# A change to a kernel

A Trainium2 kernel in raw Bass. Each change is traced through the code before it is run; then its result is given, and at the end why.

## The inputs

The reference program's inputs, by name, type and shape:

~~~text
x: float32 [16, 256, 256]
ctx_1024: float32 [16, 120, 256]
g_xattn: float32 [1]
g_ffn: float32 [1]
L0_xattn_pe: float32 [512, 64]
L0_xattn_W_in: float32 [256, 256]
L0_xattn_b_in: float32 [256]
L0_xattn_g_ln: float32 [256]
L0_xattn_beta_ln: float32 [256]
L0_xattn_Wp1: float32 [64, 320]
L0_xattn_bp1: float32 [320]
L0_xattn_Wp2: float32 [320, 256]
L0_xattn_bp2: float32 [256]
L0_xattn_a: float32 [1]
L0_xattn_g1: float32 [256]
L0_xattn_be1: float32 [256]
L0_xattn_W1a: float32 [256, 512]
L0_xattn_b1a: float32 [512]
L0_xattn_W1b: float32 [512, 256]
L0_xattn_b1b: float32 [256]
L0_xattn_g2: float32 [256]
L0_xattn_be2: float32 [256]
L0_xattn_W2a: float32 [256, 512]
L0_xattn_b2a: float32 [512]
L0_xattn_W2b: float32 [512, 256]
L0_xattn_b2b: float32 [256]
L0_ffn_Wm: float32 [256, 256]
L0_ffn_bm: float32 [256]
L0_ffn_expert_emb: float32 [32, 16]
L0_ffn_W1: float32 [16, 32, 128]
L0_ffn_b1: float32 [16, 128]
L0_ffn_W2: float32 [16, 128, 32]
L0_ffn_b2: float32 [16, 32]
L0_ffn_Wo: float32 [256, 256]
L0_ffn_bo: float32 [256]
~~~

## The kernel

This version passes the check below. Parts that the changes do not touch are left out, as marked.

~~~python
from contextlib import ExitStack
import numpy as np
import concourse.bass as bass
from concourse import mybir
ALU = mybir.AluOpType
ACT = mybir.ActivationFunctionType
AX = mybir.AxisListType
F32 = mybir.dt.float32
F16 = mybir.dt.float16
NB = 8
NC = 32
CH = 8
L = 316
K1 = 30
W = 256 + K1
# ... lines 16 to 72 left out
def flamingo_kernel(nc, xd, ctxT, peT, wp1, wp2, win, w1a, w1b, w2a, w2b, wm, wo,
                    ew1, ew2, eb, cols, rows, ident, ramp, tvec, ones, out):
    with ExitStack() as ctx:
# ... lines 76 to 80 left out
        DC = sb("DC", 8192)
        RA = sb("RA", 16384)
# ... lines 83 to 112 left out
        Z = RA[:, 8192:12288].bitcast(F16).rearrange("p (s j l b) -> p s j l b", s=2, j=128, l=2)
        ZS = RA[:, 12288:14336].bitcast(F16).rearrange("p (j x) -> p j x", j=128)
        zf = DC[:, 4096:8192]
        zst, zmv, zr = SM[:, 16:112], SM[:, 112:144], SM[:, 144:160]
        zn4 = DC[:, 0:4096].rearrange("p (s j b) -> p s j b", s=2, b=16)
# ... lines 118 to 191 left out
        s_zx = [sem(f"s_zx{u}") for u in range(4)]
# ... lines 193 to 199 left out
        a_zh, a_w2h, a_wm, a_wo, a_eb, a_ew = (sem("a_" + n) for n in ("zh", "w2h", "wm", "wo", "eb", "ew"))
# ... lines 201 to 206 left out
        v_zl, v_dc, v_rc, v_rho = (sem("v_" + n) for n in ("zl", "dc", "rc", "rho"))
# ... lines 208 to 210 left out
        v_out, v_gate, v_sum, v_max, v_rd, v_rt = (sem("v_" + n) for n in ("out", "gate", "sum", "max", "rd", "rt"))
# ... lines 212 to 234 left out
            return (v_gate, b + 1) if b < 3 else (g_gate, b - 2)
        def summed(n):
            b, g, e = iteration(n)
            return (g_ac, 15 * (n // 16) + e) if e else (v_mul, n + 1)
        def ew_mixed():
            return v_ew, 2
        def sync_program(sp):
            def load_x(key, b):
                where, there, _ = x_place(b) if key == 0 else (XS[b % 2], l_x[1][b % 2], 0)
                sp.dma_start(where.rearrange("p (t n) -> p t n", t=4),
                             xd[512 * b:512 * b + 512, :].rearrange("(t p) n -> p t n", p=128)).then_inc(there, 16)
            def load_T(c):
                if c < TR:
                    sp.wait_ge(s_wp, 64)
                else:
                    sp.wait_ge(p_conv, c - TR + 1)
                for r in range(2):
                    for a in range(2):
                        p0 = 64 * r + K1 * a
                        src = bass.AP(tensor=wpd, offset=(256 * a + 128 * r + 4 * c) * 2 * L, ap=[[1, K1], [L, CH], [1, W]])
                        sp.dma_start(slot(c)[p0:p0 + K1, :, :, :].rearrange("p q i n -> p (q i) n"), src).then_inc(l_T[c % TR], 16)
            def by_part(w):
                return w.rearrange("(k p) n -> p k n", p=128)
            def load_context(p):
                part = lambda x: x.rearrange("p (k n) -> p k n", k=2)[:, :, 512 * p:512 * p + 512]
                sp.dma_start(part(DC[:, 0:4096]), part(ctxT)).then_inc(l_c[p], 16)
            sp.dma_start(RA[0:64, 0:512], peT).then_inc(l_h, 16)
            sp.dma_start(RA[0:64, 512:832], wp1).then_inc(l_h, 16)
            sp.dma_start(CV[:, :], cols).then_inc(l_cv, 16)
            load_x(0, 0)
            sp.dma_start(RA[:, 832:1344], by_part(wp2[0:256, :])).then_inc(l_h2, 16)
            sp.dma_start(RA[0:64, 1344:1600], wp2[256:320, :]).then_inc(l_h2, 16)
            sp.dma_start(RA[:, 1600:2112], tvec).then_inc(l_h2, 16)
            sp.dma_start(XR[:, 7168:8192], by_part(win)).then_inc(l_z, 16)
            sp.dma_start(RZ[:, :], rows[:, 0:768]).then_inc(l_z, 16)
            load_context(0)
            sp.dma_start(ID[:, :], ident).then_inc(l_id, 16)
            load_context(1)
            sp.dma_start(XR[:, 0:1024], by_part(w1a)).then_inc(l_w1a, 16)
            sp.dma_start(RVS, rows[0:33, 768:1280]).then_inc(l_rv, 16)
            load_context(2)
            load_context(3)
            load_x(0, 1)
            sp.dma_start(XR[:, 1024:2048], by_part(w1b)).then_inc(l_w1, 16)
            for i, h in enumerate("hl"):
                sp.wait_ge(v_whs, i + 1)
                for a in range(2):
                    sp.dma_start(wpd.ap()[a, :, i, :].rearrange("(k p) n -> p k n", k=2),
                                 whs[h][:, :, a, :]).then_inc(s_wp, 16)
            load_x(0, 3)
            sp.wait_ge(v_nm, 1)
            load_x(0, 2)
            for c in range(TR):
                load_T(c)
            sp.wait_ge(v_nm, 2)
            load_x(0, 4)
            sp.dma_start(WMS, by_part(wm)).then_inc(l_w2, 16)
            sp.dma_start(WOS, by_part(wo)).then_inc(l_w2, 16)
            sp.dma_start(XR[:, 4096:5120], by_part(w2a)).then_inc(l_w2, 16)
            sp.dma_start(XR[:, 5120:6144], by_part(w2b)).then_inc(l_w2, 16)
            sp.wait_ge(p_ctx, 4)
            sp.dma_start(XR[0:98, 6144:8192], ew1).then_inc(l_w2, 16)
# ... lines 297 to 306 stand in the diff
                    load_x(0, 5 if s == 2 else 6)
                if s == 4:
                    swap_context(0)
                for c in chunks(s):
                    if c + TR < NC:
                        load_T(c + TR)
                    if c < 3:
                        swap_context(c + 1)
                    if c == 3:
                        sp.wait_ge(v_nm, 6)
                        load_x(0, 7)
                if s == NB - 1:
                    for b in range(2):
                        sp.wait_ge(v_nm, 8 - b)
                        load_x(1, b)
            sp.wait_ge(p_conv, NC)
            sp.wait_ge(v_out, NB)
            sp.dma_start(TS[96:98, :, :], ones.rearrange("p (h n) -> p h n", h=8)).then_inc(l_one, 16)
            sp.wait_ge(p_flip, NC)
            sp.dma_start(EW2[:, :], ew2).then_inc(l_w3, 16)
            sp.dma_start(RMP[:, :], ramp).then_inc(l_w3, 16)
            def spread_heads(b):
                ht = heads_of(b)
                sp.wait_ge(v_hl, 2 * b + 2)
                for q in range(4):
                    sp.dma_start(TS[64:96, q:8:4, 512 * b:512 * b + 512],
                                 ht["l"][32 * q:32 * q + 32, :].rearrange("p (g n) -> p g n", g=2)).then_inc(s_tl[b], 16)
                sp.wait_ge(*heads_high(b, 1))
                for q in range(4):
                    for r in range(2):
                        sp.dma_start(TS[32 * r:32 * r + 32, q:8:4, 512 * b:512 * b + 512],
                                     ht["h"][32 * q:32 * q + 32, :].rearrange("p (g n) -> p g n", g=2)).then_inc(s_ts[b], 16)
            for s in range(NB):
                if s >= 1 and s + 1 < NB:
                    sp.wait_ge(v_out, 8 + s)
                    load_x(1, s + 1)
                if s >= 2:
                    spread_heads(s - 2)
            def keep_weights(b):
                sp.wait_ge(v_wt, b + 1)
                sp.dma_start(wtd.ap()[b, :, :], weighed(b)).then_inc(s_wt[b], 16)
            def spread_weights(m):
                b, g, e = iteration(2 * m)
                if m >= 4:
                    sp.wait_ge(v_mul, 2 * m - 6)
                if e == 0 and g == 0:
                    sp.wait_ge(s_wt[b], 16)
                for q in range(4):
                    src = bass.AP(tensor=wtd, offset=(128 * b + 32 * q + 16 * g + e) * 512, ap=[[0, 32], [512, 2], [1, 512]])
                    sp.dma_start(WB[m % 4][32 * q:32 * q + 32, :].rearrange("p (e n) -> p e n", e=2), src).then_inc(l_wb[m % 4], 16)
            def store(b, u):
                sp.wait_ge(v_fin, 4 * b + 2 * u + 2)
                r0 = 512 * b + 256 * u
                sp.dma_start(out[r0:r0 + 256, :].rearrange("(t p) n -> p t n", p=128),
                             OB[u].rearrange("p (t n) -> p t n", t=2)).then_inc(s_out[u], 16)
            keep_weights(0)
            for m in range(4):
                if m == 2:
                    sp.wait_ge(p_l2, 16)
                spread_weights(m)
            spread_heads(6)
            for n in range(0, N, 2):
# ... lines 369 to 380 left out
        def tensor_program(pe):
# ... lines 382 to 424 left out
            def turn(t, src):
                for k in range(2):
                    if t in late_turns:
                        bank = pt("turn", t, k)
                        pe.wait_ge(a_silu, 4 * (8 + late_turns.index(t) + 2) + k + 1)
                    elif t >= NB:
                        bank = take_pt("turn", t, k)
                    else:
                        bank = pt("turn", t, k)
                        if t:
                            pe.wait_ge(a_silu, 4 * (t - 1) + k + (1 if t < 5 else 3))
                        else:
                            pe.wait_ge(v_tap, 2)
                    for i in range(4):
                        a = pe.transpose(bank[:, 128 * i:128 * i + 128], src[:, 256 * i + 128 * k:256 * i + 128 * k + 128], ID[:, :])
                    a.then_inc(p_turn, 1)
            def affine_bias(u, p):
                for k in range(2):
                    w = XR[:, 4096 * u + 512 * k:4096 * u + 512 * k + 512].rearrange("p (n c i) -> p n c i", n=4, c=4)
                    for c in range(4):
                        m = pe.matmul(p[32 * c:32 * c + 1, :].rearrange("p (n i) -> p n i", n=4), col((C_BE1, C_BE2)[u] + k),
                                      w[:, :, c, :], start=(k == 0), stop=(k == 1))
                m.then_inc(p_be, 1)
            def layer1(j, t, w):
                pe.wait_ge(v_lo, 2 * t + 2)
                xt = XT[t % 2]
                for n in range(4):
                    pa = PA[:, 512 * n:512 * n + 512]
                    if j == 0 and n % 2 == 0:
                        pe.wait_ge(v_ctx, 3 + n // 2)
                    if j == 3 and n == 2:
                        pe.wait_ge(v_be, 2)
                    if j and (n > 1 or j >= NB):
                        pe.wait_ge(a_silu, 4 * (j - 1) + n + 1)
                    if 5 <= j < NB and n == 0:
                        pe.wait_ge(a_co, UPTO[j - (j < 7)])
                    for i, (k, (a, b)) in enumerate((k, ab) for k in range(2) for ab in THREE):
                        m = pe.matmul(pa, w[a][:, 512 * k + 128 * n:512 * k + 128 * n + 128], xt[b][:, 512 * k:512 * k + 512],
                                      start=(i == 0), stop=(i == 5))
                    m.then_inc(p_l1, 1)
            def layer2(j, w, halfway=None):
                o = [PB[:, 256 * t:256 * t + 256] for t in range(4)]
                bias = BR[:, 256 * (j // NB):256 * (j // NB) + 256].unsqueeze(1).broadcast_to([128, 2, 256])
                for h in range(2):
                    pe.matmul(PB[:, 512 * h:512 * h + 512].rearrange("p (t n) -> p t n", t=2), ON[:, 0:128], bias,
                              start=True, stop=False)
                for k in range(4):
                    if k == 2 and halfway:
                        halfway()
                    pe.wait_ge(g_slo, 4 * j + k + 1)
                    for t in range(4):
                        for a, b in THREE:
                            m = pe.matmul(o[t], S[b][:, 512 * k + 128 * t:512 * k + 128 * t + 128],
                                          w[a][:, 1024 + 256 * k:1024 + 256 * k + 256],
                                          start=False, stop=(k == 3 and t % 2 == 1 and a + b == THREE[2]))
                m.then_inc(p_l2, 1)
            def conv(c, s):
                t = slot(c)
                if c >= 2:
                    pe.wait_ge(a_co, c - 1)
                if c >= 8 and c % 8 == 0:
                    pe.wait_ge(v_dc, c)
                if c % 8 == 1:
                    pe.wait_ge(a_silu, 4 * s + (2 if s < 7 else -2))
                if c == 0:
# ... lines 490 to 497 stand in the diff
                        for q in range(4):
                            j = 4 * c + q
                            z = Z[p0:p1, 0, j, :, :].rearrange("p l b -> p (l b)") if r == k2 else ZS[p0:p1, j, :]
                            a = pe.matmul(CS[c % 2][32 * q:32 * q + m, r, :], z[:, 0:m],
                                          t[p0:p1, q, i, K1 * k2:K1 * k2 + 256], start=(x == 0), stop=(x == 3))
                a.then_inc(p_conv, 1)
            def flip(c, s):
                if c >= 2:
                    pe.wait_ge(v_dc, c - 1)
                if c % 8 == 0:
                    pe.wait_ge(v_out, s)
                pe.wait_ge(a_co, c + 1)
                for h in range(2):
                    f = (CL if last(c) else CF[c % 2])[:, h, :].rearrange("p (q r x) -> p q r x", q=4, r=2)
                    for r in range(2):
                        m = pe.transpose(f[:, :, r, :], CO[c % 2][:, 256 * r + 128 * h:256 * r + 128 * h + 128], ID[:, :])
                m.then_inc(p_flip, 1)
            def convs(s):
                for c in chunks(s):
                    if turn_ahead(c):
                        first_turn(turn_ahead(c))
                    conv(c, s)
                    if c % 8:
                        flip(c - 1, s)
                    if last(c):
                        flip(c, s)
            def gated_turn(b):
                pe.wait_ge(a_n2, b + 1)
                turn(turn2(b), XN)
            def first_gated():
                gated_turn(0)
            def third_turn(b):
                pe.wait_ge(*((a_n3, b + 1) if b < 7 else (v_n3, 1)))
                turn(turn3(b), WSP[:, 1024 * b:1024 * b + 1024])
            def first_turn(t):
                pe.wait_ge(v_nm, t + 1)
                turn(t, XN0[t % 3])
            def heads(b):
                t = turn3(b)
                xt = XT[t % 2]
                pe.wait_ge(v_lo, 2 * t + 2)
                for g in range(2):
                    bank = take_pt("head", b, g)
                    for i, (k, (a, bb)) in enumerate((k, ab) for k in range(2) for ab in THREE):
                        m = pe.matmul(bank, WM[a][:, 256 * k + 128 * g:256 * k + 128 * g + 128], xt[bb][:, 512 * k:512 * k + 512],
                                      start=(i == 0), stop=(i == 5))
                    m.then_inc(p_head, 1)
            def logits(b, p):
                ht = heads_of(b)
                pe.wait_ge(*heads_high(b, 1))
                pe.wait_ge(v_hl, 2 * b + 2)
                for t in range(4):
                    for g in range(2):
                        for j, (a, bb) in enumerate(THREE):
                            m = pe.matmul(p[:, 128 * t:128 * t + 128].rearrange("p (q g e) -> p q g e", q=4, g=2)[:, :, g, :],
                                          ht[bb][:, 512 * g + 128 * t:512 * g + 128 * t + 128], EB[a][:, :],
                                          start=(j == 0), stop=(j == 2))
                m.then_inc(p_lg, 1)
            def weights_turned(b, bank):
                pe.wait_ge(v_rt, 14 * b + 14)
                for t in range(4):
# ... lines 559 to 578 left out
            for s in range(1, NB + 1):
# ... lines 580 to 592 left out
                else:
                    pe.wait_ge(v_out, s - 1)
# ... lines 595 to 601 left out
            for s in range(NB):
                if s >= 1:
                    pe.wait_ge(v_out, 8 + s - 1)
# ... lines 605 to 612 left out
                if s >= 3:
                    if s == 3:
                        pe.wait_ge(v_eb, 1)
                    pe.wait_ge(v_out, 8 + s)
# ... lines 617 to 623 left out
            def up(k):
# ... lines 625 to 628 left out
                elif k >= 2:
# ... lines 630 to 696 left out
            pe.wait_ge(v_out, 15)
# ... lines 698 to 701 left out
            for n in range(N + 1):
                if n == HEADS6:
                    heads(6)
                    pe.wait_ge(v_out, 16)
# ... lines 706 to 730 left out
        def vector_program(ve):
            def split_lo(w, hi, lo, done, scale=SC):
                ve.scalar_tensor_tensor(out=lo, in0=w, scalar=scale, in1=hi, op0=ALU.mult, op1=ALU.subtract).then_inc(done, 1)
# ... lines 734 to 739 left out
            def turn_lo(t):
                for k in range(2):
# ... lines 742 to 746 left out
                    ve.tensor_tensor(lo, pt("turn", t, k), hi, ALU.subtract).then_inc(v_lo, 1)
# ... lines 748 to 771 left out
            def apply(src, dst, mv, rs, done):
                for t in range(4):
                    a = ve.tensor_scalar(dst[:, 256 * t:256 * t + 256], src[:, 256 * t:256 * t + 256],
                                         mv[:, 2 * t:2 * t + 1], rs[:, t:t + 1], ALU.subtract, ALU.mult)
# ... lines 776 to 782 left out
            def first_norm(b):
                o = 160 + 48 * (b % 3)
                mv, rs = SM[:, o + 24:o + 32], SM[:, o + 32:o + 40]
                x, there, count = x_place(b)
                ve.wait_ge(there, count)
                norm_stats(b, x)
                norm_aggr(b)
                ve.wait_ge(v_ag, b + 1)
                ve.tensor_scalar(rs[:, 0:4], mv[:, 1:8:2], EPS, None, ALU.add)
                ve.tensor_scalar(rs[:, 4:8], mv[:, 1:8:2], 1.0 + EPS, EPS * EPS, ALU.mult, ALU.add).then_inc(v_ep, 1)
# ... lines 793 to 817 left out
            def third_stats(b):
                i = norm3(b)
                ve.wait_ge(v_out, 9 + b)
# ... lines 821 to 824 left out
            def heads_hi(b):
                ht = heads_of(b)
                for g in range(2):
                    ve.wait_ge(p_head, 2 * b + g + 1)
                    ve.tensor_scalar(ht["h"][:, 512 * g:512 * g + 512], pt("head", b, g), col(C_BM + g), None,
                                     ALU.add).then_inc(v_hh, 1)
            def last_norm(t):
                sm, mv, rs = place(norm3(7))
                if t == 0:
                    ve.wait_ge(g_pow, norm3(7) + 1)
                c0 = 1024 * 7 + 256 * t
                a = ve.tensor_scalar(WSP[:, c0:c0 + 256], XR[:, c0:c0 + 256], mv[:, 2 * t:2 * t + 1], rs[:, t:t + 1],
                                     ALU.subtract, ALU.mult)
                if t == 3:
                    a.then_inc(v_n3, 1)
            def heads_lo(b):
                ht = heads_of(b)
                for g in range(2):
                    ve.wait_ge(*heads_high(b, g))
                    ve.scalar_tensor_tensor(out=ht["l"][:, 512 * g:512 * g + 512], in0=pt("head", b, g), scalar=col(C_BM + g),
                                            in1=ht["h"][:, 512 * g:512 * g + 512], op0=ALU.add,
                                            op1=ALU.subtract).then_inc(v_hl, 1)
            def taps(d):
                ve.wait_ge(p_tap, d + 1)
                if d == 0:
                    ve.wait_ge(a_wnd, 1)
                    ve.wait_ge(g_zero, 1)
                for a in range(2):
                    m = ve.scalar_tensor_tensor(
                        out=whf[:, d, a, 59 + a:315 + a], in0=PB[:, 512 * d + a:512 * d + 512:2],
                        scalar=CV[:, C_BP2 + d:C_BP2 + d + 1], in1=wnd[:, a:512:2], op0=ALU.add, op1=ALU.mult)
                m.then_inc(v_tap, 1)
            def context(p):
                q0 = 2 * (p % 2)
                ve.wait_ge(p_ctx, p + 1)
                ve.tensor_tensor(
                    zf[:, 1024 * p:1024 * p + 1024].rearrange("p (b n) -> p b n", b=4),
                    PA[:, 512 * q0:512 * q0 + 1024].rearrange("p (b n) -> p b n", b=4),
                    row(R_BIN).unsqueeze(1).broadcast_to([128, 4, 256]), ALU.add).then_inc(v_ctx, 1)
            def context_stats(p):
                ve.wait_ge(v_ctx, p + 1)
                for b in range(4):
                    bb = 4 * p + b
                    a = ve.bn_stats(zst[:, 6 * bb:6 * bb + 6], zf[:, 256 * bb:256 * bb + 256])
                a.then_inc(v_zst, 1)
            def context_part(i0, i1):
                for i in range(i0, i1):
                    bb = i % 16
                    x = zf[:, 256 * bb:256 * bb + 256]
                    if i == 16:
                        ve.wait_ge(v_zg, 1)
                        ve.wait_ge(g_zpow, 1)
                    if i < 16:
                        a = ve.scalar_tensor_tensor(out=x, in0=x, scalar=zmv[:, 2 * bb:2 * bb + 1], in1=row(R_GLN),
                                                    op0=ALU.subtract, op1=ALU.mult)
                    else:
                        a = ve.scalar_tensor_tensor(
                            out=zn4[:, :, :, bb].rearrange("p s j -> p j s"), in0=x.rearrange("p (j s) -> p j s", s=2),
                            scalar=zr[:, bb:bb + 1], in1=row(R_BLN).rearrange("p (j s) -> p j s", s=2),
                            op0=ALU.mult, op1=ALU.add)
                    if bb == 15:
# ... lines 886 to 900 stand in the diff
                    ve.wait_ge(v_w1l, 3)
                    ve.wait_ge(p_be, 1)
                elif b in (4, 5):
                    ve.wait_ge(v_w2l, 3)
                    ve.wait_ge(p_be, 2)
                elif b in (6, 7):
# ... lines 907 to 917 stand in the diff
                ve.wait_ge(v_dc, NC)
                ve.tensor_tensor(xr, xr, DC[:, 1024 * b:1024 * b + 1024], ALU.mult).then_inc(v_gate, 1)
            def second_sum(b):
                xs = XS[b % 2]
                ve.wait_ge(l_x[1][b % 2], 16 * (b // 2 + 1))
                ve.scalar_tensor_tensor(out=xs, in0=XR[:, 1024 * b:1024 * b + 1024], scalar=GXS, in1=xs,
                                        op0=ALU.mult, op1=ALU.add).then_inc(v_sum, 1)
            def second_out(b):
                ve.wait_ge(p_l2, 9 + b)
                ve.wait_ge(v_sum, b + 1)
                ve.scalar_tensor_tensor(out=XR[:, 1024 * b:1024 * b + 1024], in0=PB[:, :], scalar=GXS, in1=XS[b % 2],
                                        op0=ALU.mult, op1=ALU.add).then_inc(v_out, 1)
            def g16(ap):
                return ap.rearrange("p (a e) -> p a e", e=16)
            def b16(ap):
                return ap.unsqueeze(2).broadcast_to([128, 32, 16])
            def less_max(b, p):
                ve.wait_ge(p_lg, b + 1)
                ve.tensor_reduce(rm0, g16(p), AX.X, ALU.max).then_inc(v_max, 1)
                ve.wait_ge(v_max, b + 1)
                ve.wait_ge(s_tl[b], 64)
                ve.tensor_tensor(g16(ranked(b)), g16(p), b16(rm0), ALU.subtract).then_inc(v_rd, 1)
            def route(b, i):
                v, RD, RX = 14 * b, ranked(b), weighed(b)
                if i == 0:
                    ve.wait_ge(v_rd, b + 1)
                    if b:
                        ve.wait_ge(v_rt, v)
                    else:
                        ve.wait_ge(l_w3, 32)
                    m = ve.scalar_tensor_tensor(out=RQ, in0=RD, scalar=0.0, in1=RMP[:, :], op0=ALU.is_equal, op1=ALU.mult)
                elif i == 1:
                    ve.wait_ge(v_rt, v + 1)
                    m = ve.tensor_reduce(rm2, g16(RQ), AX.X, ALU.max)
                elif i == 2:
                    ve.wait_ge(v_rt, v + 2)
                    m = ve.tensor_tensor(g16(RF), g16(RQ), b16(rm2), ALU.is_equal)
                elif i == 3:
                    ve.wait_ge(v_rt, v + 3)
                    m = ve.scalar_tensor_tensor(out=RQ, in0=RF, scalar=BIG, in1=RD, op0=ALU.mult, op1=ALU.add)
                elif i == 4:
                    ve.wait_ge(v_rt, v + 4)
                    m = ve.tensor_reduce(rm, g16(RQ), AX.X, ALU.max)
                elif i == 5:
                    ve.wait_ge(a_exp, b + 1)
                    m = ve.tensor_reduce(rs_, g16(RX), AX.X, ALU.add)
                elif i == 6:
                    ve.wait_ge(v_rt, v + 5)
                    m = ve.tensor_tensor(g16(RQ), g16(RQ), b16(rm), ALU.is_equal)
                elif i == 7:
                    ve.wait_ge(v_rt, v + 6)
                    m = ve.reciprocal(rr, rs_)
                elif i == 8:
                    ve.wait_ge(v_rt, v + 7)
                    m = ve.tensor_tensor(RQ, RQ, RMP[:, :], ALU.mult)
                elif i == 9:
                    ve.wait_ge(v_rt, v + 8)
                    m = ve.tensor_tensor(g16(RX), g16(RX), b16(rr), ALU.mult)
                elif i == 10:
                    ve.wait_ge(v_rt, v + 9)
                    m = ve.tensor_reduce(rm2, g16(RQ), AX.X, ALU.max)
                elif i == 11:
                    ve.wait_ge(v_rt, v + 11)
                    m = ve.tensor_tensor(g16(RQ), g16(RQ), b16(rm2), ALU.is_equal)
                elif i == 12:
# ... lines 983 to 999 left out
            first_norm(0)
# ... lines 1001 to 1004 left out
            taps(1)
            ve.wait_ge(v_tap, 2)
            ve.tensor_scalar(whs["h"], whf, SC, None, ALU.mult).then_inc(v_whs, 1)
            ve.wait_ge(v_whs, 1)
            split_lo(whf, whs["h"], whs["l"], v_whs)
            context(0)
            context_stats(0)
            ve.wait_ge(l_rv, 16)
            ve.tensor_scalar(RVS, RVS, SC, None, ALU.mult).then_inc(v_rv, 1)
            turn_lo(0)
            once_over_twice(0)
            context(1)
            ve.wait_ge(v_sg, 1)
            for k in range(2):
                c0, c1 = 512 * k, 512 * k + 512
                ve.wait_ge(a_w1h, k + 1)
                split_lo(XR[:, c0:c1], W1["h"][:, c0:c1], W1["l"][:, c0:c1], v_w1l, G1S[k])
            first_norm(1)
            layer1_bias(0, PT[:, 0:128])
            context(2)
            normed_twice(1)
            context(3)
            ve.wait_ge(a_w1h, 3)
            split_lo(XR[:, 1024:2048], W1["h"][:, 1024:2048], W1["l"][:, 1024:2048], v_w1l)
            once_over_twice(1)
            for p in range(1, 4):
                context_stats(p)
            turn_lo(1)
            first_norm(2)
            ve.wait_ge(v_zst, 4)
            for bb in range(16):
                a = ve.bn_aggr(zmv[:, 2 * bb:2 * bb + 2], zst[:, 6 * bb:6 * bb + 6])
            a.then_inc(v_zag, 1)
            ve.wait_ge(v_zag, 1)
            ve.tensor_scalar(zr, zmv[:, 1:32:2], EPS, None, ALU.add).then_inc(v_zep, 1)
            first_out(0)
            normed_twice(2)
            once_over_twice(2)
            first_norm(3)
            for s in range(2, NB):
                if s < 5:
                    turn_lo(s)
                if s == 3:
                    layer1_bias(1, PA[:, 1024:1152])
                if s < 5:
                    context_part(*CTX[s][0])
                if s < 4:
                    twice_shift(s + 1)
                    once_over_twice(s + 1)
                elif 4 < s < NB - 1:
                    normed_twice(s + 1)
                    once_over_twice(s + 1)
                if s < 5:
                    context_part(*CTX[s][1])
                if s == 5:
                    ve.wait_ge(a_wm, 1)
                    split_lo(WMS, WM["h"][:, :], WM["l"][:, :], v_wm)
                    ve.wait_ge(a_wo, 1)
                    split_lo(WOS, WO["h"][:, :], WO["l"][:, :], v_wo)
                    for i, (c0, c1, scale) in enumerate(((0, 512, G2S[0]), (512, 1024, G2S[1]), (1024, 2048, SC))):
                        ve.wait_ge(a_w2h, i + 1)
                        split_lo(XR[:, 4096 + c0:4096 + c1], W2["h"][:, c0:c1], W2["l"][:, c0:c1], v_w2l, scale)
# ... lines 1067 to 1078 stand in the diff
                    if turn_ahead(c):
                        turn_lo(turn_ahead(c))
                    if c % 8:
                        conv_out(c - 1)
                    if c == 2:
                        normed_twice(5)
                        once_over_twice(5)
                    if c == 4:
                        first_norm(6)
                    if last(c):
                        conv_out(c)
                if s in (5, 6):
                    ve.wait_ge(a_ew, 1)
                    p0, p1 = ((32, 64), (96, 98))[s - 5]
                    split_lo(XR[p0:p1, 6144:8192], EW1[p0:p1, :], EW1[p0:p1, :], v_ew)
            gate(0)
            gated_stats(0)
            norm_shift(norm2(0))
            gate(1)
            gated_stats(1)
            turn_lo(turn2(0))
            norm_shift(norm2(1))
            first_out(7)
            gate(2)
            for s in range(NB):
                if s >= 1:
                    turn_lo(turn2(s))
                    if s + 1 < NB:
                        gated_stats(s + 1)
                        norm_shift(norm2(s + 1))
                for i in ROUTE0.get(s, ()):
                    route(0, i)
                if s >= 1:
                    second_out(s - 1)
                if s >= 2:
                    turn_lo(turn3(s - 2))
                if s >= 1:
                    third_stats(s - 1)
                second_sum(s)
                if s >= 3:
                    less_max(s - 3, PB[:, 0:512])
                if s == 7:
                    norm_shift(norm3(6))
                if s >= 2:
                    heads_lo(s - 2)
                if 1 <= s < 7:
                    norm_shift(norm3(s - 1))
            def down(n):
                b, g, e = iteration(n)
                dst = PR[n % 3] if e else AC[g]
                ve.wait_ge(p_down, n + 1)
                if n % 2 == 0:
                    ve.wait_ge(l_wb[n // 2 % 4], 64 * (n // 8 + 1))
                if e == 0 and b:
                    ve.wait_ge(g_cm, 2 * (b - 1) + g + 1)
                elif e and n > 3:
                    m = n - 3 if (n - 3) % 16 else n - 4
                    ve.wait_ge(*summed(m))
                ve.scalar_tensor_tensor(out=dst, in0=po("down", n), scalar=col(C_B2 + e),
                                        in1=WB[n // 2 % 4][:, 512 * (n % 2):512 * (n % 2) + 512],
                                        op0=ALU.add, op1=ALU.mult).then_inc(v_mul, 1)
# ... lines 1140 to 1144 left out
            def last_down(p):
# ... lines 1146 to 1165 left out
                ve.tensor_tensor(lo, ac, hi, ALU.subtract).then_inc(v_cl, 1)
# ... lines 1167 to 1209 left out
        def scalar_program(ac):
            def split_hi(w, hi, done, scale=None):
                if scale is None:
                    ac.activation(hi, w, ACT.Copy, scale=SC).then_inc(done, 1)
                else:
                    ac.activation(hi, w, ACT.Identity, scale=scale).then_inc(done, 1)
            def turn(t):
                for k in range(2):
# ... lines 1218 to 1220 left out
                    ac.activation(XT[t % 2]["h"][:, 512 * k:512 * k + 512], pt("turn", t, k), ACT.Copy).then_inc(a_hi, 1)
            def layer1(j, bcol, tiles=range(4)):
                for n in tiles:
# ... lines 1224 to 1229 left out
                        ac.wait_ge(g_slo, 4 * j + n - 3)
                    ac.activation(SF[n], pa, ACT.Silu, scale=1.0 / SC, bias=col(bcol + n)).then_inc(a_silu, 1)
            def conv_sums(c):
                ac.wait_ge(p_conv, c + 1)
                if c >= 2:
                    ac.wait_ge(p_flip, c - 1)
                ac.activation(CO[c % 2].rearrange("p (r n) -> p r n", r=2), CS[c % 2], ACT.Copy, scale=1.0 / SC).then_inc(a_co, 1)
            def heads(b):
                ht = heads_of(b)
                for g in range(2):
                    bank = pt("head", b, g)
                    ac.wait_ge(p_head, 2 * b + g + 1)
                    ac.activation(ht["h"][:, 512 * g:512 * g + 512], bank, ACT.Identity, bias=col(C_BM + g)).then_inc(a_hh, 1)
            def normed(i, src, dst, done):
                o = 160 + 48 * (i % 3) + 32
                ac.wait_ge(v_nb, i - 7)
                for t in range(4):
                    a = ac.activation(dst[:, 256 * t:256 * t + 256], src[:, 256 * t:256 * t + 256], ACT.Identity,
                                      scale=SM[:, o + t:o + t + 1], bias=SM[:, o + 4 + t:o + 5 + t])
                a.then_inc(done, 1)
            def gated_norm(b):
                ac.wait_ge(*((p_turn, 2 * turn2(b - 1) + 2) if b else (v_wo, 1)))
                normed(norm2(b), XR[:, 1024 * b:1024 * b + 1024], XN, a_n2)
            def third_norm(b):
                normed(norm3(b), XR[:, 1024 * b:1024 * b + 1024], WSP[:, 1024 * b:1024 * b + 1024], a_n3)
            def exp(b):
                ac.wait_ge(v_rd, b + 1)
                ac.wait_ge(s_ts[b], 128)
                ac.activation(weighed(b), ranked(b), ACT.Exp, scale=1.0 / (SC * SC)).then_inc(a_exp, 1)
            ac.wait_ge(l_cv, 16)
            ac.activation(SM[:, 2:4], CV[:, C_GX:C_GX + 2], ACT.Tanh).then_inc(a_tanh, 1)
            for n in range(3):
                m = 128 if n < 2 else 64
                ac.wait_ge(p_hid, n + 1)
                ac.activation(hid[0:m, 512 * n:512 * n + 512], PA[0:m, 512 * n:512 * n + 512], ACT.Silu,
                              bias=CV[0:m, C_BP1 + n:C_BP1 + n + 1]).then_inc(a_hid, 1)
            ac.activation(SM[:, 0:1], col(C_A), ACT.Exp).then_inc(a_ea, 1)
            ac.wait_ge(v_ea, 1)
            ac.wait_ge(l_h2, 48)
            ac.activation(wnd, RA[:, 1600:2112], ACT.Exp, scale=SM[:, 1:2]).then_inc(a_wnd, 1)
            ac.wait_ge(l_w1a, 16)
            ac.wait_ge(v_sg, 1)
            for k in range(2):
                split_hi(XR[:, 512 * k:512 * k + 512], W1["h"][:, 512 * k:512 * k + 512], a_w1h, G1S[k])
            turn(0)
            ac.wait_ge(v_rv, 1)
            ac.wait_ge(g_zero, 2)
            ac.activation(BR[0:1, :], RVS[0:1, :], ACT.Copy)
            ac.activation(BR[32:33, :], RVS[32:33, :], ACT.Copy).then_inc(a_br, 1)
            ac.wait_ge(l_w1, 16)
            split_hi(XR[:, 1024:2048], W1["h"][:, 1024:2048], a_w1h)
            ac.wait_ge(v_be, 1)
            layer1(0, C_B1A)
            def normed_twice(b):
                o = 160 + 48 * (b % 3)
                ac.wait_ge(v_tb, b - 2)
                ac.wait_ge(v_out, b - 2)
                for t in range(4):
                    a = ac.activation(XN0[b % 3][:, 256 * t:256 * t + 256], x_place(b)[0][:, 256 * t:256 * t + 256], ACT.Identity,
                                      scale=SM[:, o + 36 + t:o + 37 + t], bias=SM[:, o + 44 + t:o + 45 + t])
                a.then_inc(v_nm, 1)
            def context_hi(u):
# ... lines 1292 to 1298 stand in the diff
                        turn(turn_ahead(c))
                    conv_sums(c)
                    if c < 2:
                        layer1(s, C_B1A, (c + 2,))
            for s in range(1, NB):
                if s < 5:
                    turn(s)
                if s in (2, 3):
                    normed_twice(s + 1)
                if s == 5:
                    ac.wait_ge(l_w2, 96)
                    split_hi(WMS, WM["h"][:, :], a_wm)
                    split_hi(WOS, WO["h"][:, :], a_wo)
                    for k in range(2):
                        split_hi(XR[:, 4096 + 512 * k:4608 + 512 * k], W2["h"][:, 512 * k:512 * k + 512], a_w2h, G2S[k])
                    split_hi(XR[:, 5120:6144], W2["h"][:, 1024:2048], a_w2h)
                    split_hi(XR[0:98, 6144:8192], EW1[0:98, :], a_ew)
                if s == 6:
                    split_hi(EBF, EB["h"][:, :], a_eb)
                if s == 7:
                    ac.wait_ge(*ew_mixed())
                    split_hi(XR[96:97, 6144:8192], EW1[96:97, :], a_ew)
                    convs_summed(s)
                if s == 4:
                    context_hi(0)
                    context_hi(1)
                    for n in range(2):
                        layer1(s, C_B1A, (n,))
                        context_hi(n + 2)
                else:
                    layer1(s, C_B1A)
                if s < 7:
                    convs_summed(s)
            gated_norm(0)
            turn(turn2(0))
            for s in range(NB):
                if s >= 2:
                    third_norm(s - 2)
                if s == 5:
                    exp(0)
                    exp(1)
                if s + 1 < NB:
                    gated_norm(s + 1)
                if s >= 2:
                    turn(turn3(s - 2))
                layer1(8 + s, C_B2A)
                if s >= 2:
                    heads(s - 2)
                if s + 1 < NB:
                    turn(turn2(s + 1))
                else:
                    third_norm(6)
            def gelu(k):
                n, p = divmod(k, 2)
                ac.wait_ge(p_up, k + 1)
                if k == 0:
                    ac.wait_ge(g_slo, 64)
                elif k == 2:
                    ac.wait_ge(p_l2, 16)
                elif k == 4:
                    ac.wait_ge(v_out, 16)
                ac.activation(HB[n % NH][:, 1024 * p:1024 * p + 1024], pre(k)[:, :], ACT.Gelu, scale=1.0 / (SC * SC)).then_inc(a_gelu, 1)
# ... lines 1361 to 1372 left out
        def pool_program(po_):
# ... lines 1374 to 1377 left out
            def layer1_lo(j, tiles=range(4)):
                for n in tiles:
                    sh, sl = (S[h][:, 512 * n:512 * n + 512] for h in "hl")
                    po_.wait_ge(a_silu, 4 * j + n + 1)
                    po_.tensor_tensor(sl, SF[n], sh, ALU.subtract).then_inc(g_slo, 1)
# ... lines 1383 to 1385 left out
            def gate(b):
                xr = XR[:, 1024 * b:1024 * b + 1024]
                po_.wait_ge(v_out, b + 1)
# ... lines 1389 to 1398 left out
            po_.tensor_tensor(BR[32:33, :], RVS[32:33, :], BR[32:33, :], ALU.subtract).then_inc(g_br, 1)
# ... lines 1400 to 1425 left out
            for n in range(N + 1):
# ... lines 1427 to 1436 left out
                if n >= 1:
# ... lines 1438 to 1446 left out
                    if e == 15:
                        hi, lo = (combined(b, g)[h][:, :] for h in "hl")
                        po_.wait_ge(v_cm, 2 * b + g + 1)
                        po_.tensor_tensor(lo, AC[g], hi, ALU.subtract).then_inc(g_cm, 1)
# ... lines 1451 to 1466 left out
def kernel(**inputs):
# ... lines 1468 to 1474 left out
    for k2 in range(2):
        times = [2 * (2 * K1 - 1 - K1 * k2 - k) + par for par in range(2) for k in range(K1)]
        ctxT[:, :, :, 64 * k2:64 * k2 + 2 * K1] = a["ctx_1024"][:, times, :].reshape(16, 2 * K1, 2, 128).transpose(3, 2, 0, 1)
# ... lines 1478 to 1521 left out
~~~

## The check

Each version is built for the chip and then run in the instruction-level simulator with its race detector on. The run must end, and the outputs must be finite and agree with the reference within bounds. A version can fail by a data race, a semaphore race, a deadlock, NaN or inf, wrong values, a read of memory that it has not written, or a refusal by the build. The simulator fills memory that was never written with NaN and refuses most reads of bytes that still belong to an earlier tile. The race detector takes semaphore waits and drains, with what follows from them, as order. Queue order serves between TensorE's matmuls and transposes, except in the row-tile case below; on another engine it does not order a compute instruction's write after an earlier compute instruction's read, whatever the distance. It also counts as data races, when nothing orders them, two engines on one PSUM bank and 32-partition quadrant, reads included; two matmuls from different row tiles of one tiling mode into one bank and quadrant; and two Pool instructions in which different Q7 cores both read or both write the same 16 partitions, the cores being counted from each operand's start partition. A wait on an engine's compute instruction covers its earlier compute instructions. Most reads of SBUF or PSUM bytes last written under another tensor's name are refused, padding included.

## Change 1, to the kernel above

~~~diff
--- before.py
+++ after.py
@@ -297,10 +297,11 @@
             sp.dma_start(EBF, eb).then_inc(l_w2, 16)
             sp.dma_start(RB[:, :], rows[:, 1280:1536]).then_inc(l_bo, 16)
             def swap_context(u):
-                sp.wait_ge(v_zl, u + 1)
-                for p0, p1 in ((0, 64), (64, 0)):
-                    sp.dma_start(ZS[p1:p1 + 2 * K1, 32 * u:32 * u + 32, :].rearrange("p j x -> p (j x)"),
-                                 Z[p0:p0 + 2 * K1, 1, 32 * u:32 * u + 32, :, :].rearrange("p j l b -> p (j l b)")).then_inc(s_zx[u], 16)
+                sp.wait_ge(v_zl, u + 2 if u else 1)
+                for j0, j1 in ((32 * u, 32 * u + 32),) if u else ((0, 16), (16, 32)):
+                    for p0, p1 in ((0, 64), (64, 0)):
+                        sp.dma_start(ZS[p1:p1 + 2 * K1, j0:j1, :].rearrange("p j x -> p (j x)"),
+                                     Z[p0:p0 + 2 * K1, 1, j0:j1, :, :].rearrange("p j l b -> p (j l b)")).then_inc(s_zx[u], 16)
             for s in range(1, NB + 1):
                 if s in (2, 4):
                     sp.wait_ge(v_nm, s + 1)
@@ -490,8 +491,10 @@
                     pe.wait_ge(v_be, 1)
                 pe.wait_ge(l_T[c % TR], 64 * (c // TR + 1))
                 if c % 8 == 0:
-                    pe.wait_ge(v_zl, c // 8 + 1)
+                    pe.wait_ge(v_zl, c // 8 + 2)
                     pe.wait_ge(s_zx[c // 8], 32)
+                if c == 4:
+                    pe.wait_ge(s_zx[0], 64)
                 for x, (i, k2, m) in enumerate(((0, 0, 32), (1, 0, 16), (1, 1, 16), (0, 1, 32))):
                     for r in range(2):
                         p0, p1 = 64 * r, 64 * r + 2 * K1
@@ -886,15 +889,18 @@
                         a.then_inc(v_zg if i < 16 else v_zb, 1)
             def context_lo(u):
                 j0, j1 = 32 * u, 32 * u + 32
-                ve.wait_ge(a_zh, u + 1)
+                ve.wait_ge(a_zh, u + 2)
                 ve.tensor_tensor(Z[:, :, j0:j1, 1, :], zn4[:, :, j0:j1, :], Z[:, :, j0:j1, 0, :], ALU.subtract).then_inc(v_zl, 1)
+            def context_lo_part(h):
+                ve.wait_ge(a_zh, 2 - h)
+                ve.tensor_tensor(Z[:, h, 0:32, 1, :], zn4[:, h, 0:32, :], Z[:, h, 0:32, 0, :], ALU.subtract).then_inc(v_zl, 1)
             def conv_out(c):
                 f = (CL if last(c) else CF[c % 2]).rearrange("p h (d l b) -> p h d b l", d=CH, l=2)
                 ve.wait_ge(p_flip, c + 1)
                 if c == 0:
-                    ve.wait_ge(v_zl, 4)
+                    ve.wait_ge(v_zl, 5)
                 ve.tensor_reduce(DC4[:, :, CH * c:CH * c + CH, :], f, AX.X, ALU.add).then_inc(v_dc, 1)
-            def first_out(b):
+            def first_out(b, tiles=range(4)):
                 ve.wait_ge(p_l2, b + 1)
                 ve.wait_ge(v_rho, b + 1)
                 if b in (0, 1):
@@ -907,11 +913,12 @@
                     ve.wait_ge(a_ew, 2)
                     ve.wait_ge(v_eb, 1)
                 o = 160 + 48 * (b % 3) + 40
-                for t in range(4):
+                for t in tiles:
                     a = ve.scalar_tensor_tensor(out=XR[:, 1024 * b + 256 * t:1024 * b + 256 * t + 256],
                                                 in0=XN0[b % 3][:, 256 * t:256 * t + 256], scalar=SM[:, o + t:o + t + 1],
                                                 in1=PB[:, 256 * t:256 * t + 256], op0=ALU.mult, op1=ALU.add)
-                a.then_inc(v_out, 1)
+                if 3 in tiles:
+                    a.then_inc(v_out, 1)
             def gate(b):
                 xr = XR[:, 1024 * b:1024 * b + 1024]
                 ve.wait_ge(v_out, b + 1)
@@ -1067,12 +1074,17 @@
                 if s == 6:
                     ve.wait_ge(a_eb, 1)
                     split_lo(EBF, EB["h"][:, :], EB["l"][:, :], v_eb)
-                first_out(s - 1)
                 if s == 4:
-                    for u in range(4):
+                    first_out(3, (0, 1))
+                    context_lo_part(1)
+                    context_lo_part(0)
+                    first_out(3, (2, 3))
+                    for u in range(1, 4):
                         context_lo(u)
-                elif s + 2 < NB:
-                    first_norm(s + 2)
+                else:
+                    first_out(s - 1)
+                    if s + 2 < NB:
+                        first_norm(s + 2)
                 if s < 5:
                     context_part(*CTX[s][2])
                 for c in chunks(s):
@@ -1292,7 +1304,10 @@
                 j0, j1 = 32 * u, 32 * u + 32
                 if u == 0:
                     ac.wait_ge(v_zb, 1)
-                ac.activation(Z[:, :, j0:j1, 0, :], zn4[:, :, j0:j1, :], ACT.Copy).then_inc(a_zh, 1)
+                    for h in (1, 0):
+                        ac.activation(Z[:, h, j0:j1, 0, :], zn4[:, h, j0:j1, :], ACT.Copy).then_inc(a_zh, 1)
+                else:
+                    ac.activation(Z[:, :, j0:j1, 0, :], zn4[:, :, j0:j1, :], ACT.Copy).then_inc(a_zh, 1)
             def convs_summed(s):
                 for c in chunks(s):
                     if turn_ahead(c):
~~~

### Trace

1. The hunks in order.
 - `swap_context`: new `v_zl` threshold. For u=0 there are four DMAs into ZS instead of two, over j 0..15 and 16..31, all incrementing `s_zx[0]`.
 - `conv`: `v_zl` threshold plus one, and a new `s_zx[0]` wait of 64 at c=4. The wait of 32 at c%8==0 stays.
 - `context_lo` and the new `context_lo_part`: `a_zh` thresholds, with Z lo written in two s halves for u=0. `conv_out` at c=0 waits on `v_zl` 5.
 - `first_out`: takes a tile subset, and increments `v_out` only when tile 3 is in it.
 - Vector program at s=4: first_out(3) is split around the two parts, then context_lo(1..3).
 - `context_hi`: two ACT copies for u=0, h=1 and then h=0.

2. `a_zh` counts. ACT issues h=1 (1), h=0 (2), then u=1 (3), u=2 (4) and u=3 (5). `ve.wait_ge(a_zh, 2 - h)` gives 1 for h=1 and 2 for h=0. `context_lo` waits u+2, which is 3, 4 and 5. Each matches its producer. The `v_zb` wait still precedes the first ACT copy, and the later copies follow it on the same engine.

3. `v_zl` counts. Part h=1 gives 1, part h=0 gives 2, and u=1..3 give 3, 4 and 5. Does swap 0 at `v_zl` 1 read anything not yet written? It reads `Z[p0:p0 + 2 * K1, 1, j0:j1, :, :]`, which is only s=1, both l. The l=1 half is the first vector write, and the l=0 half is covered because that vector write waited on `a_zh` 1. The later s=0 writes touch other bytes of Z. Swaps 1..3 wait 3, 4 and 5, which are exact. This closes.

4. `conv` on Z. At c=0 the wait of 2 covers both s=0 and s=1 of j 0..31. At c=8 the wait is 3 and at c=24 it is 5. The matmuls read Z with s=0, whose lo is increment 2 for u=0. `conv_out(0)` overwrites DC, which holds zn4. Its wait of 5 follows every vector read of zn4, and context_lo(3) behind `a_zh` 5 covers the ACT reads. This closes.

5. `first_out(3, (0, 1))` then `(2, 3)`. For b=3 the printed branches from b=4 up do not apply. The repeated waits on `p_l2` 4 and `v_rho` 4 are already met at the second call. The one `v_out` increment comes after tiles 2 and 3, and a wait on it covers tiles 0 and 1, being earlier instructions of the same engine. The count of `v_out` per b is unchanged. The `else` branch keeps first_norm for s+2 < 8, as the old `elif` did. At s=4 neither version calls it there.

6. Could the interleaving deadlock? Between first_out halves the vector engine waits on `a_zh` 2, which ACT supplies in `context_hi(0)`, placed before its layer1 calls for s=4. The ACT copies need `v_zb`, which context_part increments. Where that sits depends on CTX, whose table is left out, but the old context_lo(0) waited on the same ACT copy at nearly the same place. The only thing moved behind that wait is tiles 2 and 3 of first_out(3), and so `v_out` 4. Before that copy ACT runs turn(4), and in the printed lines turn and layer1 of the earlier steps. None of those printed lines needs `v_out` 4; `normed_twice(4)` at s=3 needs only `v_out` 2. No cycle appears in the printed lines. On SP, swap 0 needs only `v_zl` 1, and load_T(TR) after it needs conv 0, which needs swap 0 already issued.

7. Operand shapes. `Z[:, h, 0:32, 1, :]` is 128 by 32 by 16, as are the zn4 slice and the l=0 slice. The dims are one fewer than before. The DMA view over 16 j values, `p j l b -> p (j l b)`, is contiguous at 16·32 = 512 fp16 elements, and the ZS side is 16 by 32. These agree.

8. `s_zx[0]`. Before the change it received two DMAs, 32 in all, and the wait of 32 was the full count. Now the loop issues, with no wait between them:
 - A: j 0..15, partitions 0→64
 - B: j 0..15, partitions 64→0
 - C: j 16..31, partitions 0→64
 - D: j 16..31, partitions 64→0

 Each increments `s_zx[0]` by 16, for 64 in total. `conv(0)` keeps `pe.wait_ge(s_zx[c // 8], 32)`.

9. Does 32 mean A and B? All four are issued from SP after the one wait on `v_zl`. Page "DMA: Bandwidth & Descriptors" of the Trainium skill says the engines of a DMA finish independently, that completion is not FIFO per issuing engine, and that with two DMAs in flight on one semaphore a wait for a partial count can pass on the later one's increments. Sixty partitions give k = 15 for each DMA, and the sequencer writes the remaining 1 at once, so even the immediate increments of C and D count towards 32. C and D together alone make 32. So the wait at 32 can be met by different sets of increments.

10. Does another wait close this? After the `s_zx[0]` wait, conv 0 reads `ZS[p0:p1, j, :]` for j 0..3, bytes written by A and B. The other waits are on `l_T`, `v_zl` and `a_co` style counts, none of which follows A or B. The wait of 64 at c=4 is the full count, and is sound for j 16..31, but it comes after conv 0..3 have read j 0..15. No print of SP shows a wait on `s_zx[0]` between the pairs.

11. Other users of one semaphore by several DMAs, for comparison. `s_wp` is waited at 64 after four DMAs, `l_w2` at 96 after six, and `l_T` at 64 per round with a `p_conv` wait before the next round. These are full counts. For u=1..3 the count of 32 is still full.

12. Weighing. The counts on `a_zh`, `v_zl` and `v_out` hold. The one fault is the partial wait of 32 on `s_zx[0]` with 64 in flight, which is structural and present on every schedule. Its consequence, conv reading ZS before A or B lands, would also be a data race on ZS, but the root is a wait that different increments can meet. The forecast is a report of a semaphore race.

Verdict before the run: it fails with a semaphore race (chance of passing: 10 in 100).

### Result

The version failed with a semaphore race.

~~~text
SemaphoreRace: PE (I-594) waits for semaphore $145 s_zx0 >= 32, which can be met by SP (I-15185) (incremented it to 16), SP (I-15186) (incremented it to 32) and also by SP (I-15187) (incremented it to 48), SP (I-15188) (incremented it to 64): on hardware the wait may pass after either.
~~~

## Trying a fix

Step 9 found it: I-594 is the wait in `conv` for `s_zx0` at 32, I-15185 and I-15186 are the DMAs of j 0..15, and I-15187 and I-15188, those of j 16..31, can supply the same 32. The second pair needs its own count.

~~~diff
--- before.py
+++ after.py
@@ -302,5 +302,5 @@
                     for p0, p1 in ((0, 64), (64, 0)):
                         sp.dma_start(ZS[p1:p1 + 2 * K1, j0:j1, :].rearrange("p j x -> p (j x)"),
-                                     Z[p0:p0 + 2 * K1, 1, j0:j1, :, :].rearrange("p j l b -> p (j l b)")).then_inc(s_zx[u], 16)
+                                     Z[p0:p0 + 2 * K1, 1, j0:j1, :, :].rearrange("p j l b -> p (j l b)")).then_inc(s_zx[u] if j0 == 32 * u else s_wp, 16)
             for s in range(1, NB + 1):
                 if s in (2, 4):
@@ -495,5 +495,5 @@
                     pe.wait_ge(s_zx[c // 8], 32)
                 if c == 4:
-                    pe.wait_ge(s_zx[0], 64)
+                    pe.wait_ge(s_wp, 96)
                 for x, (i, k2, m) in enumerate(((0, 0, 32), (1, 0, 16), (1, 1, 16), (0, 1, 32))):
                     for r in range(2):
~~~

`s_zx[0]` now gets only the pair for j 0..15, so 32 is its full count. The other pair raises `s_wp`, which SP already waited on at 64 in `load_T`, from 64 to 96; only all six DMAs meet the wait in `conv(4)`. No new semaphore is taken. The risk is a left-out user of `s_wp`, or a fault in the reordered steps that the first one hid; both seem unlikely. Chance of passing: 87 in 100.

The patched version passed the check.

The run confirms in the simulator that separate counts for the two pairs suffice, and that the change's counts hold there; the patched version was not run on a chip. The patch cures the fault. Sharing `s_wp` is safe for the wait of 64 in `load_T`, because SP issues the second pair only after it has passed that wait. It keeps both halves of the swap and the later wait at `c == 4`, and gives up nothing of the change. Neither hunk was tested alone.

## Why change 1 failed

Deciding rule: a wait for at least a count identifies the DMA increments that it counts only if every other increment on the semaphore is ordered after the wait or after the counted increments; those of I-15187 and I-15188 were ordered after neither. The message applies it, and the Trainium skill's DMA page says the same of two DMAs sharing one semaphore. Before the change `swap_context(0)` issued two DMAs, so the wait was a full count. By that page a chip running the failing version could read stale `ZS` for j 0..15 in conv 0..3; not run on a chip.

The trace in hindsight. Steps 8 to 10 decided it, and they hold. Step 6 rested partly on the left-out `CTX` table. Its statement that swap 0 needs only `v_zl` 1 leaves out that SP reaches `swap_context(0)` only after its wait for `v_nm` 5, which the change leaves as it was. The patched version keeps the split `first_out(3, ...)`, the two context parts and the shifted `v_zl` and `a_zh` counts, so its run settles the deadlock and count doubts of steps 2 to 6 in the simulator only. Step 12 named a possible data race on `ZS` as a consequence of the same wait; the check reports none in the patched version, where each pair is waited for in full before its half is read.

To carry over. When a DMA is split into several that share one semaphore, check for each wait on it that every increment which the wait does not count is ordered after the wait or after the increments that it counts. Where that fails, give the parts counts of their own or wait for the full count before the first read; a later wait on the full count does not protect reads made between the partial wait and it.
